# A change to a kernel

A Trainium2 kernel in raw Bass. Each change is traced through the code before it is run; then its result is given, and at the end why.

## The inputs

From the reference program:

~~~python
kernel_name = 'mk_flamingo_gated_d1_seqx_r4_f73c15'
~~~

The reference program's inputs, by name, type and shape:

~~~text
x: float32 [64, 128, 256]
ctx_768: float32 [64, 128, 192]
g_xattn: float32 [1]
g_ffn: float32 [1]
L0_xattn_wq: float32 [256, 256]
L0_xattn_bq: float32 [256]
L0_xattn_wk: float32 [192, 256]
L0_xattn_bk: float32 [256]
L0_xattn_wv: float32 [192, 256]
L0_xattn_bv: float32 [256]
L0_xattn_wo: float32 [256, 256]
L0_xattn_bo: float32 [256]
L0_ffn_router_w: float32 [32, 256]
L0_ffn_router_b: float32 [32]
L0_ffn_weights1: float32 [32, 256, 64]
L0_ffn_bias1: float32 [32, 64]
L0_ffn_weights2: float32 [32, 64, 256]
L0_ffn_bias2: float32 [32, 256]
~~~

## The kernel

This version passes the check below. Parts that the changes do not touch are left out, as marked.

~~~python
import concourse.bass as bass
from concourse import mybir
from concourse.alu_op_type import AluOpType as ALU
from contextlib import ExitStack
F32, F16, BF16 = mybir.dt.float32, mybir.dt.float16, mybir.dt.bfloat16
U32, I32 = mybir.dt.uint32, mybir.dt.int32
ACT = mybir.ActivationFunctionType
X = mybir.AxisListType.X
P = 128
BATCHES, D, DC = 64, 256, 192
HEADS, DH = 16, 16
E, H = 32, 64
# ... lines 13 to 15 left out
TOKENS = BATCHES * P
# ... lines 17 to 20 left out
CH = 4
# ... lines 22 to 27 left out
ROW = D + 4
REGION = TOKENS + 2 * P
PADS = (E // 2) * REGION
ROWS = PADS + P
TILES_PAD = P
TILES = TOKENS // P + E
PACK = 4
NG = 8
NT = 16
PAIRS = TILES // 2
NOBODY = 1 << 20
PADS_AT = 8
SLICE = E // GROUPS
class Group:
    def __init__(self, off):
        self.off = off
        self.par, self.tri = off % 2, off % 3
    def plus(self, d):
        return Group(self.off + d)
    def real(self):
        return 0 <= self.off < GROUPS
    def count(self, per, k=0):
        return self.off * per + k
    def halved(self, per, k=0):
        return (self.off // 2) * per + k
    def thirds(self, per, k=0):
        return (self.off // 3) * per + k
def wait(eng, sem, value):
    if isinstance(value, int) and value <= 0:
        return
    eng.wait_ge(sem, value)
def build(nc, x, ctx_t, g2, wq, bq, wk, bk, wv, bv, wo, bo, rw, rb, w1, b1, w2, b2, out):
    es = ExitStack()
    with es:
        def sb(name, shape, dt=F32):
            return es.enter_context(nc.sbuf_tensor(name, shape, dt))
        def pb(name):
            return es.enter_context(nc.psum_tensor(name, [P, 512], F32))
        def sem(name):
            return es.enter_context(nc.semaphore(name))
        q_image = nc.dram_tensor("q_image", [2, KT, 2, DH, HP, GT], F16, kind="Internal").ap()
        k_image = nc.dram_tensor("k_image", [2, KT, 2, DH, HP, GT], F16, kind="Internal").ap()
        rows = nc.dram_tensor("expert_rows", [ROWS, ROW], F32, kind="Internal").ap()
        ident = sb("ident", [P, P])
        tri = sb("tri", [P, P], BF16)
        ones = sb("ones", [P, P], BF16)
# ... lines 74 to 77 left out
        sign_e = sb("sign_e", [P, E])
        base_e = sb("base_e", [P, E])
        run = sb("run", [P, E])
# ... lines 81 to 98 left out
        pad = sb("pad", [P, ROW])
# ... lines 100 to 136 left out
        lg = sb("lg", [P, GB, E])
# ... lines 138 to 140 left out
        hot = sb("hot", [P, GB, E])
        hots = sb("hots", [P, GB, E], BF16)
        posn = sb("posn", [P, GB, E])
        pos = sb("pos", [P, GB])
        posi = sb("posi", [P, GB], U32)
        ids = sb("ids", [P, GB], I32)
        cnt = sb("cnt", [P, E])
        til = sb("til", [P, E])
        end = sb("end", [P, E])
        zero_e = sb("zero_e", [P, E])
        zero_ids = sb("zero_ids", [P, GB], I32)
        eps_c = sb("eps_c", [P, GB])
        minus = sb("minus", [P, GB])
        group_c = sb("group_c", [P, GB], I32)
        carry_p = sb("carry_p", [P, 8])
        carry_v = sb("carry_v", [P, 4])
        jcol = sb("jcol", [P, 1])
        iota_e = sb("iota_e", [P, E])
# ... lines 159 to 169 stand in the diff
        yr = xn2[:].rearrange("p (a u) n -> p a u n", a=2)
        ido = posn[:].rearrange("p b e -> p (b e)")[:, 0:NG].bitcast(U32)
        yo = [buf[:, 2 * u:2 * u + 2, :] for buf in (xin, xn) for u in range(2)]
        gn = (yin_flat.rearrange("p (a u n) -> p a u n", a=2, u=2),
              xres[:].rearrange("p (a u) n -> p a u n", a=2))
        gx = qs[:].rearrange("p a k t -> p (a k t)").rearrange("p (g a u k t) -> p g a u k t", g=2, a=2, u=2, k=KT)
        hs = ks[:].rearrange("p a k t -> p (a k t)")[:, 0:4 * P].rearrange("p (g u t) -> p g u t", g=2, u=2)
        S = [pb("S0"), pb("S1")]
        ST = [pb("ST0"), pb("ST1")]
        AV = [pb("AV0"), pb("AV1")]
        M = [pb("M0"), pb("M1")]
        names = """consts w_in w_in2 w_in3 bqk_in w_raw8 w_hi w_lo g_in tanh_done bias_in bv_wide bvwo_ready
        gb_a gb_done row_in pool_set av_set b2_w b2_hi b2_lo
        ln1_st ln1_mv ln1_sm xn_done y_hi y_t xt_ready xt_hi xt_lo q_ready q_hi q_lo k_ready k_hi k_lo
        v_ready v_done
        s_ready s_max mt_ready m_done st_ready exp_done av_ready av_out o_ready nrm_r nrm_done at_ready
# ... lines 186 to 192 stand in the diff
        y_in = [sem("y_in0"), sem("y_in1")]
        xr_in = [sem("xr_in0"), sem("xr_in1")]
        ew_in = sem("ew_in")
        q_out = sem("q_out")
        k_out = sem("k_out")
        stk = [sem("stk0"), sem("stk1"), sem("stk2")]
# ... lines 199 to 205 stand in the diff
        Q_AT = {4: 0, 5: 1}
        K_AT = {7: 0, 8: 1}
        ROUTE_AT = 3
        RANKS_AT = 11
        X2_AT = {12: 1, 14: 0}
        block = es.enter_context(nc.Block())
# ... lines 212 to 223 stand in the diff
        def tiles_schedule(fstep, lead):
            def pairs(p):
                def get(d):
                    j = p + d
                    return (j, j % 2, j % (NG // 2), j // (NG // 2)) if 0 <= j < PAIRS else None
                return get
            for p in range(-lead, PAIRS + 3):
                fstep(pairs(p))
        @block.sync
        def _(sp):
            def load_x(a):
                if not a.real():
                    return
                wait(sp, s_["xn_done"], a.count(1))
                sp.dma_start(xin[:, :, :],
                             x[a.count(GB):a.count(GB, GB), :, :].rearrange("b p n -> p b n")).then_inc(x_in[a.par], 16)
                wait(sp, s_["y_hi"], a.count(3))
# ... lines 241 to 245 left out
            sp.dma_start(wraw2[:, 0:2, :], wv.rearrange("(t p) n -> p t n", p=P)).then_inc(s_["w_in2"], 16)
            sp.dma_start(bvc[:, :], bv).then_inc(s_["bias_in"], 16)
            sp.dma_start(bo_b[:, :], bo.partition_broadcast(P)).then_inc(s_["bias_in"], 16)
            sp.dma_start(b2raw[:, 1, :], b1).then_inc(s_["bias_in"], 16)
            sp.dma_start(b2raw[:, 0, :], b2).then_inc(s_["bias_in"], 16)
            sp.dma_start(rw_raw[:, :, :], rw.rearrange("(t p) n -> p t n", p=P)).then_inc(s_["bias_in"], 16)
            sp.dma_start(rb_b[:, :], rb.partition_broadcast(P)).then_inc(s_["bias_in"], 16)
            sp.dma_start(wraw2[:, 2:4, :], wo.rearrange("(t p) n -> p t n", p=P)).then_inc(s_["w_in3"], 16)
            sp.wait_ge(s_["pool_set"], 1)
            sp.dma_start(rows[PADS:PADS + P, :], pad[:, :]).then_inc(pad_out, 16)
            for buf in range(3):
                for t in range(KT):
                    sp.dma_start(kstk[64 * t + STACK:64 * t + STACK + 1, buf, :, :],
                                 ms_row[:].unsqueeze(1).to_broadcast([1, HP, GT])).then_inc(s_["row_in"], 16)
            sp.wait_ge(s_["row_in"], 16 * 6)
            def send_max(n1):
                if n1.real():
                    wait(sp, s_["m_done"], n1.count(1, 1))
# ... lines 264 to 269 stand in the diff
                    load_x(s.plus(4))
                if a.real():
                    for t in range(KT):
                        wait(sp, s_["q_hi"], a.count(2, t + 1))
                        sp.dma_start(q_image[a.par, t, 1].rearrange("d j n -> j d n"), qs[:, 0, t, :]
                                     ).then_inc(q_out, 16)
                    for t in range(KT):
                        wait(sp, s_["q_lo"], a.count(2, t + 1))
                        sp.dma_start(q_image[a.par, t, 0].rearrange("d j n -> j d n"), qs[:, 1, t, :]
                                     ).then_inc(q_out, 16)
                    for t in range(KT):
                        wait(sp, s_["k_hi"], a.count(2, t + 1))
                        sp.dma_start(k_image[a.par, t, 0].rearrange("d j n -> j d n"), ks[:, 0, t, :]
                                     ).then_inc(k_out, 16)
                    for t in range(KT):
                        wait(sp, s_["k_lo"], a.count(2, t + 1))
                        sp.dma_start(k_image[a.par, t, 1].rearrange("d j n -> j d n"), ks[:, 1, t, :]
                                     ).then_inc(k_out, 16)
                if p.real():
                    wait(sp, s_["ew_r8"], p.count(2))
                    wait(sp, s_["ew_lo"], p.count(2))
                    sp.dma_start(w1r[:, :], w1[:, p.count(SLICE * KT * H):p.count(SLICE * KT * H, SLICE * KT * H)]).then_inc(ew_in, 16)
                    sp.dma_start(w2r[:, :], w2[:, p.count(SLICE * D):p.count(SLICE * D, SLICE * D)]).then_inc(ew_in, 16)
                send_max(n1)
                if a.real():
                    def stack(dst, src, first):
                        for t in range(KT):
                            rows_of = 64 * t
                            sp.dma_start(dst[rows_of:rows_of + DH], src[t, first]).then_inc(stk[a.tri], 16)
                            sp.dma_start(dst[rows_of + DH:rows_of + 3 * DH], src[t].rearrange("a d j n -> (a d) j n")
                                         ).then_inc(stk[a.tri], 16)
                    if g.real():
                        wait(sp, s_["st_ready"], g.count(CHUNKS, CHUNKS))
                    wait(sp, q_out, a.count(64, 64))
                    stack(qstk[:, a.tri, :, :], q_image[a.par], 1)
                    wait(sp, k_out, a.count(64, 64))
                    stack(kstk[:, a.tri, :, :], k_image[a.par], 0)
                if n1.real():
# ... lines 308 to 323 stand in the diff
                    for t in range(m, m + NG // 2):
# ... lines 325 to 335 stand in the diff
        @block.gpsimd
        def _(pool):
            g_ = nc.gpsimd
            def carry(site):
                return g_.tensor_tensor(carry_p[:, site:site + 1], zero_e[:, 0:1], zero_e[:, 0:1], ALU.add)
            g_.memset(ident[:], 0.0)
            g_.memset(tri[:], 1.0)
            g_.memset(ones[:], 1.0)
            g_.memset(ones16[:], 1.0)
            g_.memset(half[:], -0.5)
            g_.memset(zero_e[:], 0.0)
            g_.memset(eps_c[:], EPS)
            g_.memset(minus[:], -1.0)
            g_.memset(group_c[:], GT)
            g_.memset(zero_ids[:], 0)
            g_.memset(hots[:], 0.0)
            g_.iota(rank_e[:], pattern=[[-1, E]], base=E, channel_multiplier=0, allow_small_or_imprecise_dtypes=True)
            g_.iota(iota_e[:], pattern=[[1, E]], base=0, channel_multiplier=0, allow_small_or_imprecise_dtypes=True)
            g_.iota(jcol[:], pattern=[[0, 1]], base=0, channel_multiplier=1, allow_small_or_imprecise_dtypes=True)
            g_.iota(ids[:], pattern=[[P, GB]], base=-GT, channel_multiplier=1)
            g_.iota(base_e[:].rearrange("p (i o) -> p i o", o=2), pattern=[[REGION, E // 2], [REGION - 1, 2]],
                    base=0, channel_multiplier=0, allow_small_or_imprecise_dtypes=True)
            g_.iota(sign_e[:].rearrange("p (i o) -> p i o", o=2), pattern=[[0, E // 2], [-2, 2]],
                    base=1, channel_multiplier=0, allow_small_or_imprecise_dtypes=True)
            g_.memset(ms_row[:], MS)
            for n in range(PACK):
                g_.memset(places[:, :, n:n + 1], float(E ** n))
            g_.memset(v[:], 1.0)
            g_.memset(x2[:, :, :, D + 3:D + 4], 0.0)
            g_.memset(pad[:], 0.0).then_inc(s_["consts"], 1)
            pool.wait_ge(s_["consts"], 1)
            g_.memset(pad[:, D + 2:D + 3].bitcast(U32), NOBODY)
            g_.tensor_copy(run[:], base_e[:])
            g_.affine_select(out=tri[:], in_=tri[:], compare_op=ALU.is_gt, fill=0.0, base=0,
                             pattern=[[1, P]], channel_multiplier=-1)
            g_.affine_select(out=ident[:], in_=ident[:], compare_op=ALU.not_equal, fill=1.0, base=0,
                             pattern=[[1, P]], channel_multiplier=-1).then_inc(s_["pool_set"], 1)
            pool.wait_ge(s_["pool_set"], 1)
            def norm_scale(mv, st, ve, rs, nm, shift, k0):
                link = s_[st]
                g_.tensor_tensor(ve, mv[:, :, 1], eps_c[:], ALU.add).then_inc(link, 1)
# ... lines 377 to 379 left out
                g_.tensor_tensor(nm, mv[:, :, 0], rs, ALU.mult).then_inc(link, 1)
                wait(pool, link, k0(3))
                g_.tensor_tensor(shift, nm, minus[:], ALU.mult).then_inc(link, 1)
                wait(pool, link, k0(4))
            def step(s):
                nxt, a, n1, g, f, r = s.plus(4), s.plus(3), s.plus(1), s, s.plus(-1), s.plus(-2)
                if a.real():
# ... lines 387 to 390 left out
                    g_.tensor_tensor(ys[:, 0, :], yin[:, 0, :], zeros, ALU.add).then_inc(s_["y_t"], 1)
                    g_.tensor_tensor(ys[:, 2, :], yin[:, 1, :], zeros, ALU.add).then_inc(s_["y_t"], 1)
                    wait(pool, s_["y_t"], a.count(2, 2))
                    g_.tensor_tensor(ys[:, 1, :], yin[:, 0, :], ys[:, 0, :], ALU.subtract).then_inc(s_["y_hi"], 1)
# ... lines 395 to 398 left out
                    g_.tensor_tensor(ys[H:P, 2, :], yin[H:P, 1, :], ys[H:P, 2, :], ALU.subtract).then_inc(s_["y_hi"], 2)
                    wait(pool, s_["y_hi"], a.count(3, 3))
                if n1.real():
                    wait(pool, s_["ew_hi"], n1.count(2, 2))
                    o1, c1 = n1.count(SLICE * KT * P), SLICE * KT * P
                    g_.tensor_tensor(w1s[:, 1, o1:o1 + c1].rearrange("p (c u n) -> p c u n", u=2, n=H),
                                     w1r[:].rearrange("p (c n) -> p c n", n=H).unsqueeze(2).to_broadcast([P, SLICE * KT, 2, H]),
                                     w1s[:, 0, o1:o1 + c1].rearrange("p (c u n) -> p c u n", u=2, n=H),
                                     ALU.subtract).then_inc(s_["ew_lo"], 1)
                    o2, c2 = n1.count(SLICE * D), SLICE * D
                    g_.tensor_tensor(w2s[:, 1, o2:o2 + c2], w2r[:], w2s[:, 0, o2:o2 + c2],
                                     ALU.subtract).then_inc(s_["ew_lo"], 1)
                if f.real():
                    wait(pool, s_["ln2_mv"], f.count(GB, GB))
                    wait(pool, s_["ids_done"], f.count(2))
                    g_.tensor_tensor(ids[:], ids[:], group_c[:], ALU.add).then_inc(s_["ids_done"], 1)
                    norm_scale(mv2, "ln2_sm", ve2[:], x2[:, f.par, :, D], nm2[:], x2[:, f.par, :, D + 1], lambda k: f.count(4, k))
                    wait(pool, s_["ids_done"], f.count(2, 1))
                    g_.tensor_tensor(x2[:, f.par, :, D + 2].bitcast(I32), ids[:], zero_ids[:], ALU.add).then_inc(s_["ids_done"], 1)
                    wait(pool, s_["x2t_ready"], f.count(2))
                    carry(4 + s.par)
                    for b in range(GB):
                        last = g_.tensor_scalar(xn2[:, b, :], x2[:, f.par, b, 0:D], x2[:, f.par, b, D:D + 1],
                                                x2[:, f.par, b, D + 1:D + 2], ALU.mult, ALU.add)
                    last.then_inc(s_["xn2_done"], 1)
                if g.real():
                    wait(pool, xr_in[g.par], g.halved(16, 16))
                    if g.off == 0:
                        pool.wait_ge(s_["gb_done"], 1)
                    g_.tensor_tensor(xres[:, :, :], xres[:, :, :],
# ... lines 429 to 434 stand in the diff
                                              in_=x2[:, r.par, b, :], in_offset=None).then_inc(scat[r.par], 16)
                if nxt.real():
                    wait(pool, s_["ln1_mv"], nxt.count(GB, GB))
                    norm_scale(mv1, "ln1_sm", ve1[:], rs1[:], nm1[:], ve1[:], lambda k: nxt.count(4, k))
                    wait(pool, s_["xt_ready"], nxt.count(2))
                    carry(s.par)
                    for b in range(GB):
                        last = g_.tensor_scalar(xn[:, b, :], xin[:, b, :], rs1[:, b:b + 1], ve1[:, b:b + 1],
                                                ALU.mult, ALU.add)
                    last.then_inc(s_["xn_done"], 1)
            schedule(step)
            def two_tiles(n, lap):
                wait(pool, s_["f_carry"], lap * (NG // 2) + (n // 2 + 1))
                wait(pool, s_["f_out"], lap * (NG // 2) + (n // 2 + 1))
                carry(6).then_inc(s_["f_carry"], 1)
                for m in (n, n + 1):
                    g_.indirect_dma_start(out=out, out_offset=bass.IndirectOffsetOnAxis(ap=ido[:, m:m + 1], axis=0),
                                          in_=yo[m // 2][:, m % 2, :], in_offset=None, bounds_check=TOKENS - 1, oob_is_err=False
                                          ).then_inc(t_out[m], 16)
            carry(7).then_inc(s_["f_carry"], 1)
            for lap in range(TILES // NG):
                for n in range(0, NG, 2):
                    two_tiles(n, lap)
        @block.scalar
        def _(act):
# ... lines 460 to 507 left out
            def max_row(n1):
# ... lines 509 to 512 left out
                a_.activation(mrow[:, :], M[1][0:HEADS, :], ACT.Copy, scale=-1.0 / MS).then_inc(s_["m_done"], 1)
# ... lines 514 to 523 left out
            def xt_hi(a, t):
                act.wait_ge(s_["xt_ready"], a.count(2, t + 1))
                wait(act, s_["y_ready"], a.count(2, -6))
                a_.copy(xt[:, 0, t, :], M[t][:]).then_inc(s_["xt_hi"], 1)
            def q_hi(a, t):
                act.wait_ge(s_["q_ready"], a.count(2, t + 1))
                wait(act, q_out, a.count(64))
                a_.activation(qs[:, 0, t, :], M[t][:], ACT.Identity, bias=bqk8[:, 0, t:t + 1]).then_inc(s_["q_hi"], 1)
            def k_hi(a, t):
                act.wait_ge(s_["k_ready"], a.count(2, t + 1))
                wait(act, k_out, a.count(64))
                a_.activation(ks[:, 0, t, :], M[t][:], ACT.Identity, bias=bqk8[:, 1, t:t + 1]).then_inc(s_["k_hi"], 1)
            def x2_whole(a, f, n, t):
# ... lines 537 to 540 left out
                a_.copy(x2t[:, 0, t, :], M[t][:]).then_inc(s_["x2t_hi"], 1)
            def step(s):
# ... lines 543 to 561 left out
                    if a.real():
                        act.wait_ge(s_["q_ready"], a.count(2, 2))
                    if f.real():
                        act.wait_ge(s_["lg_ready"], f.count(1, 1))
                    for t in range(KT):
                        act.wait_ge(s_["at_ready"], g.count(2, t + 1))
                        a_.copy(at[:, 0, t, :], S[t][:]).then_inc(s_["at_hi"], 1)
                if a.real():
                    for t in range(2):
                        act.wait_ge(s_["v_ready"], a.count(2, t + 1))
                        wait(act, s_["av_ready"], a.count(CHUNKS, -2 * CHUNKS))
                        heads = 2 * HEADS * VW
                        vv = v[:, a.tri, t * heads:t * heads + heads].rearrange("p (h d) -> p h d", d=VW)[:, :, 0:DH]
                        a_.activation(vv, ST[t][:].rearrange("p (h d) -> p h d", d=DH), ACT.Copy,
                                      scale=1.0 / WS).then_inc(s_["v_done"], 1)
                if s.off == -3:
                    late_weights()
                if p.real():
# ... lines 580 to 589 stand in the diff
                wait(act, s_["f_t"], j + (-3))
                a_.activation(gn[j // 2 % 2][:, i, 1, :], gt[lap % 2][:, 2 * m + 1, 0:D], ACT.Identity,
                              bias=gt[lap % 2][:, 2 * m + 1, D + 1:D + 2], scale=gt[lap % 2][:, 2 * m + 1, D:D + 1]
                              ).then_inc(s_["f_norm1"], 1)
            def moved_hi(p):
                j, i, m, lap = p
                act.wait_ge(s_["f_t"], j + 1)
                wait(act, s_["f_h"], j + (-1))
                a_.copy(gx[:, i, 0, :, :, :], S[i][:].rearrange("p (u k t) -> p u k t", u=2, k=KT)).then_inc(s_["f_hi"], 1)
            def hidden_hi(p):
                j, i, m, lap = p
                act.wait_ge(s_["f_h"], j + 1)
                wait(act, s_["f_y"], j + (-1))
                a_.activation(hs[:, i, :, :], ST[i][:, 0:2 * P].rearrange("p (u t) -> p u t", u=2), ACT.Relu
                              ).then_inc(s_["f_hs"], 1)
            def relu_out(p):
                j, i, m, lap = p
                act.wait_ge(s_["f_y"], j + 1)
                wait(act, s_["f_out"], j + (-1))
# ... lines 609 to 617 left out
        def _(dve):
# ... lines 619 to 623 left out
            def early_weights():
                dve.wait_ge(s_["w_hi"], 2)
                v_.tensor_tensor(wq_s[:, 1, :, :], wraw[:, 0:2, :], wq_s[:, 0, :, :], ALU.subtract).then_inc(s_["w_lo"], 1)
                v_.tensor_tensor(wk_s[:, 1, :, :], wraw[:, 2:4, :], wk_s[:, 0, :, :], ALU.subtract).then_inc(s_["w_lo"], 1)
                dve.wait_ge(s_["w_hi"], 4)
                v_.tensor_tensor(wv_s[:, 1, :, :], wraw2[:, 0:2, :], wv_s[:, 0, :, :], ALU.subtract).then_inc(s_["w_lo"], 1)
                dve.wait_ge(s_["pool_set"], 1)
            def late_weights():
                dve.wait_ge(s_["b2_hi"], 2)
                for n in (E, 3 * E):
                    v_.tensor_tensor(b2hl[n:n + E, :, :], b2raw[n:n + E, :, :], b2hl[n:n + E, :, :], ALU.subtract).then_inc(s_["b2_lo"], 1)
                v_.tensor_tensor(etmp[:, 0:2, :], ident[:, 0:2 * E].rearrange("p (a e) -> p a e", e=E),
                                 ident[:, 2 * E:4 * E].rearrange("p (a e) -> p a e", e=E), ALU.add).then_inc(s_["b2_lo"], 1)
                dve.wait_ge(s_["b2_lo"], 3)
                v_.tensor_tensor(pick16[:], etmp[:, 0, :], etmp[:, 1, :], ALU.add).then_inc(s_["b2_lo"], 1)
                v_.tensor_tensor(rw_s[:, 1, :, :], rw_raw[:], rw_s[:, 0, :, :], ALU.subtract).then_inc(s_["w_lo"], 1)
                dve.wait_ge(s_["bvwo_ready"], 1)
                v_.tensor_tensor(gbias[:], AV[0][:, 0:D], bo_b[:], ALU.add).then_inc(s_["gb_a"], 1)
                dve.wait_ge(s_["gb_a"], 1)
                dve.wait_ge(s_["tanh_done"], 1)
                v_.tensor_scalar(gbias[:], gbias[:], tg[:, 0:1], None, ALU.mult).then_inc(s_["gb_done"], 1)
                dve.wait_ge(s_["w_hi"], 7)
                v_.tensor_tensor(wo_s[:, 1, :, :], wraw2[:, 2:4, :], wo_s[:, 0, :, :], ALU.subtract).then_inc(s_["w_lo"], 1)
# ... lines 647 to 666 left out
            def rank_post(r, n):
                link = s_["rk_link"]
                if n == 0:
                    dve.wait_ge(s_["rk_ready"], r.count(1, 1))
                    v_.tensor_tensor(posn[:], M[0][:, 0:GB * E].rearrange("p (b e) -> p b e", b=GB),
                                     run[:].unsqueeze(1).to_broadcast([P, GB, E]), ALU.add).then_inc(link, 1)
                    dve.wait_ge(link, r.count(3, 1))
                    v_.tensor_tensor(run[:], M[0][:, GB * E:GB * E + E], run[:], ALU.add).then_inc(s_["rk_read"], 1)
                    v_.tensor_tensor(posn[:], posn[:], hot[:], ALU.mult).then_inc(link, 1)
# ... lines 676 to 685 left out
            def lo_part(dst, src, hi, ready, n, done, bias=None):
                dve.wait_ge(s_[ready], n)
                if bias is None:
                    v_.tensor_tensor(dst, src, hi, ALU.subtract).then_inc(s_[done], 1)
                else:
                    v_.scalar_tensor_tensor(out=dst, in0=src, scalar=bias, in1=hi, op0=ALU.add,
                                            op1=ALU.subtract).then_inc(s_[done], 1)
            def logits(f):
                dve.wait_ge(s_["lg_ready"], f.count(1, 1))
                v_.scalar_tensor_tensor(out=lg[:], in0=M[0][:, 0:GB * E].rearrange("p (b e) -> p b e", b=GB), scalar=1.0 / WS,
                                        in1=rb_b[:].unsqueeze(1).to_broadcast([P, GB, E]), op0=ALU.mult, op1=ALU.add
                                        ).then_inc(s_["lg_done"], 1)
            def route(r, n):
                link = s_["route"]
                ranks_e = rank_e[:].unsqueeze(1).to_broadcast([P, GB, E])
                if n == 0:
                    dve.wait_ge(s_["lg_done"], r.count(1, 1))
                    v_.reduce_max(lmax[:], lg[:], X).then_inc(link, 1)
                if n == 1:
                    dve.wait_ge(link, r.count(5, 1))
                    v_.tensor_tensor(pick[:], lg[:], lmax[:].unsqueeze(2).to_broadcast([P, GB, E]), ALU.is_ge).then_inc(link, 1)
                if n == 2:
                    dve.wait_ge(link, r.count(5, 2))
                    v_.tensor_tensor(pick[:], pick[:], ranks_e, ALU.mult).then_inc(link, 1)
# ... lines 710 to 712 left out
                if n == 4:
                    dve.wait_ge(link, r.count(5, 4))
                    v_.tensor_tensor(hot[:], ranks_e, first[:].unsqueeze(2).to_broadcast([P, GB, E]),
                                     ALU.is_equal).then_inc(link, 1)
                if n == 5:
                    dve.wait_ge(link, r.count(5, 5))
                    v_.tensor_tensor(hots[:], hot[:], sign_e[:].unsqueeze(1).to_broadcast([P, GB, E]), ALU.mult
                                     ).then_inc(s_["hot_done"], 1)
            def step(s):
                nxt, a, n1, g, f, r = s.plus(4), s.plus(3), s.plus(1), s, s.plus(-1), s.plus(-2)
                for c in range(CHUNKS):
# ... lines 724 to 732 left out
                    if a.real() and c - 1 in XN_AT:
                        t = XN_AT[c - 1]
                        lo_part(xt[:, 1, t, :], M[t][:], xt[:, 0, t, :], "xt_hi", a.count(2, t + 1), "xt_lo")
                    if a.real() and c - 1 in Q_AT:
                        t = Q_AT[c - 1]
                        lo_part(qs[:, 1, t, :], M[t][:], qs[:, 0, t, :], "q_hi", a.count(2, t + 1), "q_lo", bqk8[:, 0, t:t + 1])
                    if a.real() and c - 1 in K_AT:
                        t = K_AT[c - 1]
                        lo_part(ks[:, 1, t, :], M[t][:], ks[:, 0, t, :], "k_hi", a.count(2, t + 1), "k_lo", bqk8[:, 1, t:t + 1])
# ... lines 742 to 745 left out
                    if f.real() and c - 1 in X2_AT:
                        t = X2_AT[c - 1]
                        lo_part(x2t[:, 1, t, :], M[t][:], x2t[:, 0, t, :], "x2t_hi", f.count(2, 2 - t), "x2t_lo")
                if nxt.real() and n1.real():
                    next_stats(nxt)
                if s.off == -4:
                    next_stats(nxt)
                    early_weights()
                if s.off == -3:
                    late_weights()
                if g.real():
                    banks = [bank[:].rearrange("p (h d) -> p h d", d=32) for bank in (S[0], S[1], AV[0], AV[1])]
                    for part in ((0, 1, 2), (3,)):
# ... lines 759 to 761 left out
                        for b in part:
                            dve.wait_ge(s_["nrm_r"], g.count(4, b + 1))
                            v_.tensor_tensor(an[:, b, :].rearrange("p (h d) -> p h d", d=DH), banks[b][:, :, 0:DH],
                                             rec[:, b, :].unsqueeze(2).to_broadcast([P, HEADS, DH]), ALU.mult
# ... lines 766 to 771 left out
                if g.real():
                    dve.wait_ge(s_["xb_done"], g.count(1, 1))
                    pg = g.plus(-2)
                    if pg.real():
                        wait(dve, scat[pg.par], pg.halved(16 * GB, 16 * GB))
                    for t in range(2):
                        dve.wait_ge(s_["y_ready"], g.count(2, t + 1))
                        v_.scalar_tensor_tensor(out=x2[:, g.par, 2 * t:2 * t + 2, 0:D],
                                                in0=M[t][:].rearrange("p (b n) -> p b n", b=2), scalar=1.0 / WS,
                                                in1=xres[:, 2 * t:2 * t + 2, :], op0=ALU.mult, op1=ALU.add
                                                ).then_inc(s_["x2_done"], 1)
                if g.real():
                    dve.wait_ge(s_["x2_done"], g.count(2, 2))
            schedule(step)
            link, n = s_["t_link"], [0]
            def then(ins):
                n[0] += 1
                ins.then_inc(link, 1)
                dve.wait_ge(link, n[0])
            def floored(dst, src, add):
                then(v_.tensor_scalar(dst, src, float(add), 1.0 / P, ALU.add, ALU.mult))
# ... lines 793 to 804 stand in the diff
            then(v_.reduce_sum(eidx[:, 0:1], ecmp[:], X))
            then(v_.tensor_scalar(ehot[:], iota_e[:], eidx[:, 0:1], None, ALU.is_equal))
            then(v_.tensor_tensor(etmp[:, 3, :], end[:], til[:], ALU.subtract))
            then(v_.tensor_tensor(etmp[:, 0, :], etmp[:, 3, :], ehot[:], ALU.mult))
            then(v_.tensor_scalar(etmp[:, 3, :], sign_e[:], -1.0, (P - 1) / 2.0, ALU.add, ALU.mult))
# ... lines 810 to 818 stand in the diff
            v_.tensor_scalar(eidx[:, 0:1], eidx[:, 0:1], float(E - 1), None, ALU.min).then_inc(s_["t_cols"], 1)
            dve.wait_ge(s_["t_tr"], 1)
            then(v_.tensor_copy(trow[:, 1, :], M[0][0:1, P:2 * P]))
            packed = pick[0:1].rearrange("p b e -> p (b e)").rearrange("p (w n) -> p w n", n=PACK)
            then(v_.tensor_tensor(packed, M[0][0:1, 0:P].rearrange("p (w n) -> p w n", n=PACK), places[:], ALU.mult))
            then(v_.reduce_sum(ecmp[0:1, 0:TILES_PAD // PACK], packed, X))
            v_.tensor_copy(trow[:, 0, 0:TILES_PAD // PACK], ecmp[0:1, 0:TILES_PAD // PACK]).then_inc(s_["t_rows"], 1)
            def normed(p):
                j, i, m, lap = p
                dve.wait_ge(t_in[2 * j % NT], 2 * j // NT * 16 + 16)
                wait(dve, s_["f_t"], j + (-3))
                v_.tensor_scalar(gn[j // 2 % 2][:, i, 0, :], gt[lap % 2][:, 2 * m, 0:D], gt[lap % 2][:, 2 * m, D:D + 1],
                                 gt[lap % 2][:, 2 * m, D + 1:D + 2], ALU.mult, ALU.add).then_inc(s_["f_norm"], 1)
            def moved_lo(p):
                j, i, m, lap = p
                dve.wait_ge(s_["f_hi"], j + 1)
                v_.tensor_tensor(gx[:, i, 1, :, :, :], S[i][:].rearrange("p (u k t) -> p u k t", u=2, k=KT),
                                 gx[:, i, 0, :, :, :], ALU.subtract).then_inc(s_["f_lo"], 1)
            def hidden_lo(p):
                j, i, m, lap = p
                dve.wait_ge(s_["f_hs"], j + 1)
                v_.scalar_tensor_tensor(out=hs[H:P, i, :, :], in0=ST[i][H:P, 0:2 * P].rearrange("p (u t) -> p u t", u=2),
                                        scalar=0.0, in1=hs[H:P, i, :, :], op0=ALU.max, op1=ALU.subtract
                                        ).then_inc(s_["f_hlo"], 1)
            def finish(p):
                j, i, m, lap = p
                dve.wait_ge(s_["f_yr"], j + 1)
                for u in range(2):
                    wait(dve, t_out[2 * m + u], lap * 16)
                v_.scalar_tensor_tensor(out=yo[m], in0=yr[:, i, :, :], scalar=tg[:, 1:2], in1=gt[lap % 2][:, 2 * m:2 * m + 2, 0:D],
                                        op0=ALU.mult, op1=ALU.add)
                v_.tensor_copy(ido[:, 2 * m:2 * m + 2], gt[lap % 2][:, 2 * m:2 * m + 2, D + 2].bitcast(U32)).then_inc(s_["f_out"], 1)
            def fstep(at_):
                for d, stage in ((0, moved_lo), (-1, hidden_lo), (2, normed), (-3, finish)):
                    p = at_(d)
                    if p is not None:
                        stage(p)
            tiles_schedule(fstep, lead=2)
        @block.tensor
        def _(pe):
            t_ = nc.tensor
            pe.wait_ge(s_["pool_set"], 1)
            pe.wait_ge(s_["w_lo"], 3)
            def late_weights():
                pe.wait_ge(s_["av_set"], 1)
                pe.wait_ge(s_["bv_wide"], 1)
                pe.wait_ge(s_["w_in3"], 16)
                for t in range(KT):
                    last = t_.matmul(AV[0][:, 0:D], bvb[:, t, :], wraw2[:, 2 + t, :], start=(t == 0), stop=(t == KT - 1))
                last.then_inc(s_["bvwo_ready"], 1)
            def scores_wait(n1, c):
                if c == 0:
                    pe.wait_ge(stk[n1.tri], n1.thirds(128, 128))
# ... lines 872 to 881 left out
            def score_pairs(n1, g, c):
# ... lines 883 to 889 left out
                for i in range(CH):
                    cols = slice(i * P, (i + 1) * P)
                    if n1.real():
                        row, hp = 64 * (cs // 2), CH * (cs % 2) + i
                        last = t_.matmul(S[(c + 1) % 2][:, cols], qstk[row:row + STACK, n1.tri, hp, tok],
                                         kstk[row:row + STACK, n1.tri, hp, tok], start=True, stop=True)
                        if i == CH - 1:
                            last.then_inc(s_["s_ready"], 1)
                    if g.real():
                        row, hp = 64 * (ct // 2), CH * (ct % 2) + i
                        last = t_.matmul(ST[c % 2][:, cols], kstk[row:row + STACK + 1, g.tri, hp, tok],
                                         qstk[row:row + STACK + 1, g.tri, hp, tok], start=True, stop=True)
                        if i == CH - 1:
                            last.then_inc(s_["st_ready"], 1)
            def times_v(g, c):
# ... lines 905 to 911 left out
                for i in range(CH):
                    h = (b * HEADS + CH * cc + i) * VW
                    last = t_.matmul(AV[b % 2][32 * i:32 * i + VW, cc * P:(cc + 1) * P], v[:, g.tri, h:h + VW],
                                     pt[:, c % NPT, i * P:(i + 1) * P], start=True, stop=True)
                last.then_inc(s_["av_ready"], 1)
            def max_t(n1, a, f):
# ... lines 918 to 922 left out
                for b in range(GB):
                    last = t_.transpose(M[1][0:HEADS, b * P:(b + 1) * P], mx[:, b, :], ident[:])
                last.then_inc(s_["mt_ready"], 1)
            def normed_t(a, n1, f, t):
                if t == 0:
                    pe.wait_ge(s_["xn_done"], a.count(1, 1))
                wait(pe, s_["k_lo"], a.count(2, t - 1) if a.off > 0 else 0)
# ... lines 930 to 933 left out
                for b in range(GB):
                    last = t_.transpose(M[t][:, b * P:(b + 1) * P], xn[:, b, t * P:(t + 1) * P], ident[:])
                last.then_inc(s_["xt_ready"], 1)
            def queries(a, m):
                pe.wait_ge(s_["xt_lo"], a.count(2, 2))
                split_matmul(M[m][:], [(wq_s[:, i, t, m * P:(m + 1) * P], xt[:, j, t, :])
                                       for t in range(KT) for i, j in THREE]).then_inc(s_["q_ready"], 1)
            def keys(a, m):
# ... lines 942 to 945 left out
                split_matmul(M[m][:], [(wk_s[:, i, t, col], ys[:, j, :]) for i, t, j in
                                       ((0, 0, 0), (1, 0, 0), (0, 0, 1), (0, 1, 2), (1, 1, 2))]
                             ).then_inc(s_["k_ready"], 1)
            def x2_t(a, f, r, t):
# ... lines 950 to 957 left out
                for b in range(GB):
                    last = t_.transpose(M[t][:, b * P:(b + 1) * P], xn2[:, b, t * P:(t + 1) * P], ident[:])
                last.then_inc(s_["x2t_ready"], 1)
            def ranks(r, a):
# ... lines 962 to 966 left out
                t_.matmul(M[0][:, 0:GB * E], tri[:], oh, start=True, stop=False)
                for b in range(1, GB):
                    last_b = b == GB - 1
                    t_.matmul(M[0][:, b * E:GB * E], ones[:], oh[:, 0:(GB - b) * E], start=False, stop=last_b)
                for b in range(GB):
                    last = t_.matmul(M[0][:, GB * E:GB * E + E], ones[:], oh[:, b * E:(b + 1) * E],
# ... lines 973 to 976 left out
            def split_matmul(bank, pairs):
                for n, (w, m) in enumerate(pairs):
                    last = t_.matmul(bank, w, m, start=(n == 0), stop=(n == len(pairs) - 1))
                return last
            THREE = ((0, 0), (1, 0), (0, 1))
            def step(s):
# ... lines 983 to 998 left out
                def heads_back(b):
                    pe.wait_ge(s_["av_out"], g.count(4, b + 1))
                    bank = (S[0], S[1], AV[0], AV[1])[b]
                    for cc in range(4):
                        last = t_.transpose(bank[:, cc * P:(cc + 1) * P], ot[:, b, cc * P:(cc + 1) * P], ident[:])
# ... lines 1004 to 1018 left out
                if s.off == -2:
# ... lines 1020 to 1032 left out
                if f.real():
                    pe.wait_ge(s_["x2t_lo"], f.count(2, 2))
                    for b in range(GB):
                        tok = slice(b * P, (b + 1) * P)
                        last = split_matmul(M[0][:, b * E:(b + 1) * E],
                                            [(x2t[:, i, t, tok], rw_s[:, j, t, :]) for t in range(KT) for i, j in THREE])
                    last.then_inc(s_["lg_ready"], 1)
                if g.real():
                    pe.wait_ge(s_["nrm_done"], g.count(4, 4))
                    for t in range(KT):
                        for b in range(GB):
                            last = t_.transpose(S[t][:, b * P:(b + 1) * P], an[:, b, t * P:(t + 1) * P], ident[:])
# ... lines 1045 to 1047 left out
                if s.off == -3:
                    late_weights()
                if g.real():
                    if f.real():
                        pe.wait_ge(s_["lg_done"], f.count(1, 1))
                    elif a.real():
                        pe.wait_ge(s_["k_lo"], a.count(2, 2))
                    if n1.real():
                        pe.wait_ge(s_["m_done"], n1.count(1, 1))
                    for t in range(KT):
                        pe.wait_ge(s_["at_lo"], g.count(2, t + 1))
                        for b in range(GB):
                            tok = slice(b * P, (b + 1) * P)
                            for n, (i, j) in enumerate(THREE):
                                last = t_.matmul(M[b // 2][:, (b % 2) * D:(b % 2) * D + D], at[:, i, t, tok], wo_s[:, j, t, :],
                                                 start=(t == 0 and n == 0 and b % 2 == 0),
                                                 stop=(t == KT - 1 and n == 2 and b % 2 == 1))
                            if t == KT - 1 and b % 2:
                                last.then_inc(s_["y_ready"], 1)
            schedule(step)
            pe.wait_ge(s_["t_cols"], 1)
            for n in range(2):
                last = t_.transpose(M[0][0:1, n * P:(n + 1) * P], eidx[:, n:n + 1], ident[:])
            last.then_inc(s_["t_tr"], 1)
            pe.wait_ge(s_["t_rows"], 1)
            pe.wait_ge(s_["ew_lo"], 2 * GROUPS)
            pe.wait_ge(s_["ew_hi"], 2 * GROUPS)
            pe.wait_ge(s_["b2_lo"], 4)
            words, held, one = {}, {}, {}
            def experts(j):
                for u in range(2):
                    t = 2 * j + u
                    one[t] = pe.snap((words[t // PACK] >> (5 * (t % PACK))) & (E - 1))
                    held[t] = pe.snap(one[t] * D)
            def moved(p):
                j, i, m, lap = p
                pe.wait_ge(s_["f_norm"], j + 1)
                wait(pe, s_["f_lo"], j + (-1))
                for u in range(2):
                    if u:
                        pe.wait_ge(s_["f_norm1"], j + 1)
                    for k in range(KT):
                        col = u * D + k * P
                        last = t_.transpose(S[i][:, col:col + P], gn[j // 2 % 2][:, i, u, k * P:(k + 1) * P], ident[:])
                last.then_inc(s_["f_t"], 1)
            def hidden(p):
                j, i, m, lap = p
                pe.wait_ge(s_["f_lo"], j + 1)
                wait(pe, s_["f_hlo"], j + (-1))
                for u in range(2):
                    e = held[2 * j + u]
                    bank = ST[i][:, u * P:(u + 1) * P]
                    t_.matmul(bank, b2hl[:, 1, 0:P], pick16[:, bass.ds(one[2 * j + u], 1)].to_broadcast([P, P]), start=True, stop=False)
                    for n in range(KT * 3):
                        k, (w, x_) = n // 3, THREE[n % 3]
                        last = t_.matmul(bank, w1s[:, w, bass.ds(e + k * P, P)], gx[:, i, x_, u, k, :],
                                         start=False, stop=(n == KT * 3 - 1))
                last.then_inc(s_["f_h"], 1)
            def output(p):
                j, i, m, lap = p
                pe.wait_ge(s_["f_hlo"], j + 1)
                wait(pe, s_["f_yr"], j + (-1))
                for u in range(2):
                    cols = bass.ds(held[2 * j + u], D)
                    bank = AV[i][:, u * D:(u + 1) * D]
                    t_.matmul(bank, pick16[:, bass.ds(one[2 * j + u], 1)].to_broadcast([P, P]), b2hl[:, 0, :], start=True, stop=False)
                    t_.matmul(bank, hs[:, i, u, :], w2s[:, 0, cols], start=False, stop=False)
                    last = t_.matmul(bank, hs[:, i, u, :], w2s[:, 1, cols], start=False, stop=True)
# ... lines 1116 to 1169 left out
~~~

## The check

Each version is built for the chip and then run in the instruction-level simulator with its race detector on. The run must end, and the outputs must be finite and agree with the reference within bounds. A version can fail by a data race, a semaphore race, a deadlock, NaN or inf, wrong values, a read of memory that it has not written, or a refusal by the build. The simulator fills memory that was never written with NaN and refuses most reads of bytes that still belong to an earlier tile.

## Change 1, to the kernel above

~~~diff
--- before.py
+++ after.py
@@ -159,11 +159,10 @@
         ecmp = sb("ecmp", [P, E])
         eidx = sb("eidx", [P, 2])
         ehot = sb("ehot", [P, E])
-        etmp = sb("etmp", [P, 4, E])
-        ered = sb("ered", [P, 4])
+        etmp = sb("etmp", [P, 5, E])
+        ered = sb("ered", [P, 5])
         places = sb("places", [1, TILES_PAD // PACK, PACK])
         trow = w1r[0:1, 0:2 * P].bitcast(U32).rearrange("p (a b) -> p a b", a=2)
-        prow = sb("prow", [1, E], U32)
         yin_flat = yin[:].rearrange("p a n -> p (a n)")
         gt = (x2[:].rearrange("p a b n -> p (a b) n"),
               v[:].rearrange("p a n -> p (a n)")[:, 0:NG * ROW].rearrange("p (b n) -> p b n", b=NG))
@@ -186,7 +185,7 @@
         at_hi at_lo xb_done y_ready x2_done ln2_st ln2_mv ln2_sm xn2_done x2t_ready x2t_hi x2t_lo
         lg_ready lg_done route hot_done rk_ready rk_read rk_link pos_done ids_done
         ew_r8 ew_hi ew_lo
-        t_link p_rows t_cols t_tr t_rows
+        t_link t_cols t_tr t_rows
         f_norm f_norm1 f_t f_hi f_lo f_h f_hs f_hlo f_y f_yr f_out f_carry""".split()
         s_ = {n: sem(n) for n in names}
         x_in = [sem("x_in0"), sem("x_in1")]
@@ -199,7 +198,7 @@
         m_in = [sem("m_in0"), sem("m_in1")]
         scat = [sem("scat0"), sem("scat1")]
         pad_out = sem("pad_out")
-        pads_done = [sem(f"pads_done{n}") for n in range(E // PADS_AT)]
+        pads_done = sem("pads_done")
         t_in = [sem(f"t_in{n}") for n in range(NT)]
         t_out = [sem(f"t_out{n}") for n in range(NG)]
         XN_AT = {0: 0, 1: 1}
@@ -212,12 +211,6 @@
         def schedule(step):
             for n in range(-4, GROUPS + 2):
                 step(Group(n))
-        def pad_rows(eng, k):
-            for e in range(PADS_AT * k, PADS_AT * k + PADS_AT, PADS_AT // 2):
-                ends = nc.values_load_multi_w_load_instructions(prow[0:1, e:e + PADS_AT // 2], engines=[eng.engine],
-                                                                min_val=0, max_val=PADS)[1]
-                for r in ends:
-                    eng.dma_start(rows[bass.ds(r, P), :], pad[:, :]).then_inc(pads_done[k], 16)
         def load_row(eng, row, first, n, top):
             return nc.values_load_multi_w_load_instructions(trow[0:1, row, bass.ds(first, n)], engines=[eng.engine],
                                                             min_val=0, max_val=top)[1]
@@ -264,6 +257,10 @@
                     for half in range(2):
                         sp.dma_start(qstk[64 * half + STACK:64 * half + STACK + 1, n1.tri, :, :],
                                      mrow[HP * half:HP * half + HP, :]).then_inc(m_in[n1.par], 16)
+            def first_rows(k):
+                for e in range(PADS_AT * k, PADS_AT * k + PADS_AT):
+                    row = (e // 2) * REGION + (REGION - P) * (e % 2)
+                    sp.dma_start(rows[row:row + P, :], pad[:, :]).then_inc(pads_done, 16)
             def step(s):
                 a, p, n1, g = s.plus(3), s.plus(2), s.plus(1), s
                 if s.off > -4:
@@ -308,16 +305,13 @@
                     wait(sp, s_["x2_done"], n1.count(2))
                     sp.dma_start(xres[:, :, :],
                                  x[n1.count(GB):n1.count(GB, GB), :, :].rearrange("b p n -> p b n")).then_inc(xr_in[n1.par], 16)
+                if -2 <= s.off < E // PADS_AT - 2:
+                    first_rows(s.off + 2)
             schedule(step)
-            def pads_landed(k):
-                sp.wait_ge(pads_done[k], 16 * PADS_AT)
-            sp.wait_ge(s_["p_rows"], 1)
+            sp.wait_ge(s_["t_rows"], 1)
             sp.wait_ge(pad_out, 16)
-            pad_rows(sp, 0)
-            sp.wait_ge(s_["t_rows"], 1)
             wait(sp, scat[0], 16 * GB * GROUPS // 2)
             wait(sp, scat[1], 16 * GB * GROUPS // 2)
-            pads_landed(0)
             def tiles_of(k):
                 for m in range(k * NG, k * NG + NG, NG // 2):
                     first = load_row(sp, 1, m, NG // 2, PADS)
@@ -325,11 +319,7 @@
                         wait(sp, s_["f_out"], t // 2 + 1 - NT // 2)
                         sp.dma_start(gt[t % NT // NG][:, t % NG, :], rows[bass.ds(first[t - m], P), :]
                                      ).then_inc(t_in[t % NT], 16)
-            tiles_of(0)
-            pad_rows(sp, 3)
-            for k in range(1, TILES // NG):
-                if k < E // PADS_AT:
-                    pads_landed(k)
+            for k in range(TILES // NG):
                 tiles_of(k)
             for n in range(NG):
                 wait(sp, t_out[n], 16 * TILES // NG)
@@ -429,6 +419,8 @@
                                      gbias[:].unsqueeze(1).to_broadcast([P, GB, D]), ALU.add).then_inc(s_["xb_done"], 1)
                 if r.real():
                     wait(pool, s_["pos_done"], r.count(1, 1))
+                    if r.off == 0:
+                        pool.wait_ge(pads_done, 16 * E)
                     carry(2 + s.par)
                     for b in range(GB):
                         g_.indirect_dma_start(out=rows[:, :], out_offset=bass.IndirectOffsetOnAxis(ap=posi[:, b:b + 1], axis=0),
@@ -580,10 +572,6 @@
                     expert_raw(p)
                     expert_hi(p)
             schedule(step)
-            act.wait_ge(s_["p_rows"], 1)
-            act.wait_ge(pad_out, 16)
-            pad_rows(act, 1)
-            pad_rows(act, 2)
             def normed(p):
                 j, i, m, lap = p
                 act.wait_ge(t_in[(2 * j + 1) % NT], (2 * j + 1) // NT * 16 + 16)
@@ -793,12 +781,9 @@
                 then(v_.tensor_scalar(dst, dst, -0.498, 8388608.0, ALU.add, ALU.add))
                 then(v_.tensor_scalar(dst, dst, 8388608.0, 1.0, ALU.subtract, ALU.max))
             dve.wait_ge(s_["rk_read"], GROUPS)
-            then(v_.tensor_scalar(etmp[:, 0, :], sign_e[:], -1.0, (P - 1) / 2.0, ALU.add, ALU.mult))
-            then(v_.tensor_tensor(etmp[:, 1, :], etmp[:, 0, :], run[:], ALU.add))
-            v_.tensor_copy(prow[:], etmp[0:1, 1, :]).then_inc(s_["p_rows"], 1)
-            dve.wait_ge(s_["p_rows"], 1)
             then(v_.tensor_tensor(cnt[:], run[:], base_e[:], ALU.subtract))
             then(v_.tensor_tensor(cnt[:], cnt[:], sign_e[:], ALU.mult))
+            v_.tensor_scalar(etmp[:, 4, :], cnt[:], float(P), 0.0, ALU.subtract, ALU.max)
             floored(til[:], cnt[:], P - 1)
             then(v_.tensor_tensor_scan(end[:], til[:], zero_e[:], 0.0, ALU.add, ALU.add))
             then(v_.tensor_scalar(ecmp[:], end[:], jcol[:, 0:1], None, ALU.is_le))
@@ -810,9 +795,11 @@
             then(v_.tensor_tensor(etmp[:, 3, :], etmp[:, 3, :], base_e[:], ALU.add))
             then(v_.tensor_tensor(etmp[:, 1, :], etmp[:, 3, :], ehot[:], ALU.mult))
             then(v_.tensor_tensor(etmp[:, 2, :], sign_e[:], ehot[:], ALU.mult))
+            then(v_.tensor_tensor(etmp[:, 4, :], etmp[:, 4, :], ehot[:], ALU.mult))
             then(v_.tensor_copy(etmp[:, 3, :], ehot[:]))
             then(v_.reduce_sum(ered[:], etmp[:], X))
             then(v_.tensor_scalar(eidx[:, 1:2], jcol[:], ered[:, 0:1], float(P), ALU.subtract, ALU.mult))
+            then(v_.tensor_scalar(eidx[:, 1:2], eidx[:, 1:2], ered[:, 4:5], None, ALU.min))
             then(v_.tensor_scalar(eidx[:, 1:2], eidx[:, 1:2], ered[:, 2:3], ered[:, 1:2], ALU.mult, ALU.add))
             then(v_.tensor_scalar(ered[:, 3:4], ered[:, 3:4], -float(PADS), float(PADS), ALU.mult, ALU.add))
             then(v_.tensor_tensor(eidx[:, 1:2], eidx[:, 1:2], ered[:, 3:4], ALU.add))
~~~

### Trace

1. The hunks in order.
- `etmp` grows to [P,5,E], `ered` to [P,5]; `prow` goes.
- Semaphore `p_rows` goes; the `pads_done` list becomes one semaphore.
- `pad_rows` (register-addressed pad writes) goes.
- SP gets `first_rows(k)`: static DMAs from `pad` into `rows`, each `then_inc(pads_done, 16)`.
- SP calls it at the end of `step` for `-2 <= s.off < E // PADS_AT - 2`; the tail loses the `p_rows` and `pads_landed` waits.
- Pool waits `pads_done` at 16*E before its first scatter.
- ACT loses the waits on `p_rows` and `pad_out`, with two pad batches.
- DVE drops the `prow` computation, computes max(cnt-P, 0) in `etmp[:, 4, :]`, selects it by `ehot`, and clamps the tile offset with `ALU.min`.

2. Space. `etmp` adds 128 bytes per partition, `ered` adds 4, and `prow` gives back 32 x 4 = 128. The net is 4 bytes before rounding. The semaphore count falls by four. Nothing printed still names `prow` or `p_rows`.

3. Pad addresses. REGION = 8192 + 256 = 8448. For e=0, row = 0, so rows 0..127. For e=1, row = 8448-128 = 8320, so 8320..8447. For e=31, row = 15*8448 + 8320 = 135040, ending at 135167 = PADS-1. `base_e` for odd experts is i*REGION + REGION-1 with sign -1, so these are the first 128 rows each expert fills. All 32 ranges are disjoint and stay below the static block `rows[PADS:PADS + P]`.

4. Is `pad` complete when SP reads it? Pool clears it, waits on `consts`, writes NOBODY, and increments `pool_set` on a later instruction of its queue. SP executes `sp.wait_ge(s_["pool_set"], 1)` before the schedule. The source bytes are ready, and no printed line writes them later.

5. Counts. E // PADS_AT = 4, so offs -2, -1, 0, 1 call k = 0..3, each issuing 8 DMAs. The total is 32 x 16 = 512, and Pool waits for 16*E = 512. Only the full total meets this wait, so the Trainium skill's warning on several DMAs sharing one semaphore does not bite: a partial mix of completions cannot reach 512.

6. Could the new wait deadlock? Pool reaches `r.off == 0` at s=2, after its a, n1, f and g parts. SP must finish step 1. There `load_x` of group 5 needs `xn_done` 5, from nxt=4 at Pool step 0. The wait `x2_done` at n1.count(2) = 4 needs g=0 and g=1, whose `xb_done` comes from Pool steps 0 and 1; DVE waits on `scat` only once pg = g-2 is real, from g=2. `send_max` needs `m_done` 3, and the stack needs `st_ready` of g=1, both step-1 work. SP also issues `xr_in` for group 2 before `first_rows(3)`. None of these needs the scatter at Pool step 2, so no cycle forms in the printed lines.

7. Pad write against token scatter. They now hit the same rows, so order matters. The pool wait precedes the first `indirect_dma_start` into `rows`, and all later scatters follow it on Pool's stream. Completed pad writes therefore precede every token write. SP's tile loads wait on both `scat` semaphores at 16*4*16/2 = 512, which carries the pads' order with it, plus `pad_out`.

8. Offsets. With cnt=300 and even sign, `til` is 3 and the raw offsets are 0, 128, 256; the clamp is 172, so the third tile reads 172..299, all tokens. With an odd sign, start = base - 127 - 172 = base - 299, covering down to the last token at base - 299. With cnt=40, the clamp is 0 and the tile reads 40 tokens and 88 pad rows whose id is NOBODY, dropped by `bounds_check`. With cnt=0, `floored` still gives one tile, all pads. With cnt=128 one tile at 0. No read reaches an unwritten row.

9. Unused tiles. For j beyond the total, `ehot` is all zero, so `ered[:, 4:5]` is 0, min gives 0, times 0 plus 0, plus PADS. The result is PADS, within the `top` of `load_row`. All numbers stay below 2^24, so fp32 is exact.

10. `etmp[:, 4, :]` is first written without `then`. Is its later read ordered? Many `then` instructions follow on DVE, each waited for, before the multiply by `ehot`. The VectorE queue is strict FIFO in the Trainium skill's PSUM page, and a later completed instruction covers the earlier write. `cnt` itself was waited for. `reduce_sum(ered[:], etmp[:], X)` reads five slices, 0 to 4, all written. The in-place `min` has a [P,1] fp32 scalar and None, a form already used with `is_equal`.

11. Removed waits on ACT. Its `normed` writes `gn`, over `yin` and `xres`, but first waits on `t_in`. Those loads follow SP's waits on `t_rows` and on all scatters; Pool's last scatter is at s=17, after its reads of those buffers. SP's own loads into `x2` and `v` keep the `t_rows` and `scat` waits. `trow` is read only after `t_rows`. The chain closes.

12. Output writes. Is each row of `out` still written once? No: for cnt=300, tile 1 holds tokens 128..255 and tile 2 holds 172..299, so 84 tokens are scattered twice. Within `two_tiles` both DMAs can be issued back to back on `t_out[m]` and `t_out[m + 1]` with no wait between them. The DMA page of the Trainium skill says DMAs on one queue are not ordered in completion. Both writes carry the same token's result from the same `rows` entry; only rounding between DVE and ACT normalisation can differ, so either winner is in bounds. As values this is harmless. As a memory access it is an unordered write pair to the same DRAM rows, through run-time indices. Each indirect DMA names each row once within itself.

13. Weighing. Counts, addresses, deadlock, coverage and numerics close. The riskiest new access is the duplicate scatter into `out`; no wait orders it, and it would be met as a data race if the detector resolves indirect rows across one queue. The value result is safe because both writers carry the same row. The other new overlap, pads under tokens, is closed by `pool.wait_ge(pads_done, 16 * E)`. The forecast leans to a pass, with the race as the main alternative.

Verdict before the run: it passes the check (chance of passing: 69 in 100).

### Result

The version failed with a data race.

~~~text
RaceCondition: Single-core race (core 0)
WRITE(out) without proper synchronization with prior op WRITE(out) that updates t_out1 to 16, but this WRITE only waited on t_out1 >= 0. Both are SDMA packets (numbered per (queue, engine) ring, over the whole run, in the order their producers registered them): prior is packet #65 on SWDGE queue 0 (qPoolDynamic) engine 7; current is packet #66 on SWDGE queue 0 (qPoolDynamic) engine 0: different SDMA engines of one queue, and nothing but a waited semaphore orders packets across engines. Remedy: wait the earlier DMA's semaphore before issuing the later one, or keep every packet of one destinatio [cut]
Prior Instruction I-3254 :  PL DMACopy out=[dt.float32@out_set:[[256, 8192], [1, 256]]] in=[dt.float32@xin_set+256:[[1024, 128], [1, 256]], dt.uint32@posn_set+1:[[128, 128], [1, 1]], R[Pool_val_8191_3252]] queue=qPoolDynamic mode=Copy oob_is_err=False cce_op=AluOpType.bypass single_packet=False ant_dge_precooked=False  update:S[t_out1]+=16
Current Instruction I-3260 :  PL DMACopy out=[dt.float32@out_set:[[256, 8192], [1, 256]]] in=[dt.float32@xin_set+512:[[1024, 128], [1, 256]], dt.uint32@posn_set+2:[[128, 128], [1, 1]], R[Pool_val_8191_3258]] queue=qPoolDynamic mode=Copy oob_is_err=False cce_op=AluOpType.bypass single_packet=False ant_dge_precooked=False  update:S[t_out2]+=16
~~~

## Trying a fix

Step 12 found it: I-3254 on `t_out1` and I-3260 on `t_out2` are neighbouring tiles in `two_tiles`, racing on `out` across engines 7 and 0. Only neighbours overlap, so each scatter needs its predecessor's completion, across pairs and laps too. The remedy text is cut.

~~~diff
--- before.py
+++ after.py
@@ -441,4 +441,5 @@
                 carry(6).then_inc(s_["f_carry"], 1)
                 for m in (n, n + 1):
+                    wait(pool, t_out[m - 1], 16 * ((lap * NG + m - 1) // NG + 1))
                     g_.indirect_dma_start(out=out, out_offset=bass.IndirectOffsetOnAxis(ap=ido[:, m:m + 1], axis=0),
                                           in_=yo[m // 2][:, m % 2, :], in_offset=None, bounds_check=TOKENS - 1, oob_is_err=False
~~~

Every scatter into `out` now follows the full completion of the one before. For m = 0 the wait takes `t_out[-1]`, the semaphore of tile 7, at 16*lap, which is skipped in lap 0; otherwise it takes 16*(lap+1). Each counted DMA was issued earlier on Pool, so no cycle arises, and the next increment of that semaphore is issued after the wait. The clamped tile rewrites equal results. A further fault hidden in later tiles is the remaining risk. Chance of passing: 88 in 100.

The patched version passed the check.

The pass confirms that ordering neighbouring scatters removes the race; the patched version was not run on a chip. It orders more than needed: disjoint tiles wait too, so no two scatters into `out` overlap any more. The duplicate rows remain; `finish`, which fills `ido`, could instead give them `NOBODY`, which would need to know which rows of a tile are duplicates. The forecast's "rewrites equal results" is too strong: neighbouring tiles are normalised on DVE and ACT, so rounding may differ.

## Why change 1 failed

The deciding rule is the one that step 12 cites: DMAs on one queue are not ordered in completion, so without a waited completion semaphore or an explicit drain between them one DMA's writes are not ordered against another's. The new clamp moves the last tile of an expert back, so where its count is above 128 and not a multiple of 128, that tile overlaps the one before it and both scatter the shared tokens into `out`. Before the change, offsets were multiples of 128, so tiles were disjoint and tail rows were pads dropped by `bounds_check=TOKENS - 1`.

A chip would likely be unharmed (not run): both writers carry the same token's result, differing at most by rounding.

The trace in hindsight. Step 13 went wrong. Step 12 had found the duplicate writes and that nothing orders them, yet step 13 made the race depend on "if the detector resolves indirect rows across one queue" and leaned to a pass. Equal values were allowed to soften a check that asks for ordering as well.

Step 12 was also too narrow. It placed the pair inside one `two_tiles`, but the message's pair crosses calls: `t_out1` belongs to the first and `t_out2` to the next. The printed waits between them, `f_carry` and `f_out`, order DVE and Pool work and not the first DMA's completion. That is why the patched version waits before every tile and not only before the second of a call.

The counts and addresses in steps 3, 5 and 6 recount correctly.

To carry over. When a change lets tiles overlap so that reads avoid padding, follow the overlapping rows to the scatter that writes them out: two DMAs to one row without a waited semaphore or an explicit drain between them are a race for this check, even when both carry the same value.
